# A change to a kernel

A Trainium2 kernel in raw Bass. Each change is traced through the code before it is run; then its result is given, and at the end why.

## The inputs

From the reference program:

~~~python
kernel_name = 'mk_adaln_ffn_d2_seqx_r8_1f5007'
~~~

The reference program's inputs, by name, type and shape:

~~~text
x: float32 [64, 32, 512]
cond_128: float32 [64, 128]
fside_S_0: float32 [32]
L0_cond_weight: float32 [32, 8, 9]
L0_cond_c_weight: float32 [32, 128]
L0_ffn_weight: float32 [512, 512]
L1_cond_W0: float32 [128, 128]
L1_cond_b0: float32 [128]
L1_cond_W1: float32 [128, 128]
L1_cond_b1: float32 [128]
L1_cond_W2: float32 [128, 8]
L1_cond_b2: float32 [8]
L1_cond_weight: float32 [8, 32, 32, 1]
L1_cond_bias_k: float32 [8, 32]
L1_ffn_kernel: bool [512, 512]
L1_ffn_scale: float32 []
~~~

## The kernel

This version passes the check below. Parts that the changes do not touch are left out, as marked.

~~~python
from contextlib import ExitStack
import concourse.bass as bass
from concourse import mybir
P = 128
F32 = mybir.dt.float32
F32R = mybir.dt.float32r
F16 = mybir.dt.float16
U8 = mybir.dt.uint8
ALU = mybir.AluOpType
ACT = mybir.ActivationFunctionType
AX_X = mybir.AxisListType.X
QMAX = 127.0
HALF_BIAS = 1536.0
ROUND = 1.5 * 2.0 ** 23 + 0x6600
TINY = 1.2e-38
def adaln_ffn(nc, x, cond, fside, conv_w, cond_w, ffn0_w, w0, b0, w1, b1, w2, b2, mix_w, mix_b,
              ffn1_w, ffn1_scale, out):
    B, C, L = x.shape
    D = cond.shape[1]
    _, CG, TAPS = conv_w.shape
    G = C // CG
    NK = w2.shape[1]
    NB = P // C
    NT = B // NB
    LC = L // P
    PAD = TAPS // 2
    SH = 2
    MS = (TAPS + 1) // SH
    CH = C // 2
    GH = G // 2
    NR = P // (CH * SH)
    HL = L // SH
    XW = L + 2 * PAD
    OL = P // C
    OH = C // OL
    NQ = B * C // 512
    NX = 2
    NX1 = 6
    NH = 3
    WARM = (7, 3)
    assert D == P and CH * SH == C and NR == 4 and MS * SH == TAPS + 1 and NT == 16 and NQ == 4
    x_rows = x.rearrange("b c l -> (b c) l")
    out_rows = out.rearrange("b c l -> (b c) l")
    with ExitStack() as ctx:
        def sb(name, shape, dt=F32):
            return ctx.enter_context(nc.sbuf_tensor(name, shape, dt))
        def sem(name):
            return ctx.enter_context(nc.semaphore(name))
        ident = sb("ident", [P, P])
        ident_h = sb("ident_h", [P, P], F16)
        ones = sb("ones", [P, P])
        ones_r = sb("ones_r", [2, P], F32R)
        half_col = sb("half_col", [P, 1])
        table_col = sb("table_col", [P, 2])
        group_mask = sb("group_mask", [C, G])
        fold = sb("fold", [C, CH])
        row_mask = sb("row_mask", [P, 2 * NR])
        low_high = sb("low_high", [P, 2])
        ident_p = sb("ident_p", [P, P], F16)
        conv_pad = sb("conv_pad", [C, CG, TAPS + 3])
        conv_spread = sb("conv_spread", [C, SH, MS, G, CG, SH])
        conv_st = sb("conv_st", [P, MS, CH, SH])
        fside_row = sb("fside_row", [1, C])
        fside_rep = sb("fside_rep", [1, C, SH])
        bias_col = sb("bias_col", [P, 2, NT])
        cond_raw = sb("cond_raw", [B, D])
        cond_w_raw = sb("cond_w_raw", [C, D])
        cond_T = sb("cond_T", [D, B])
        cond_wT = sb("cond_wT", [D, C, SH])
        q_raw = sb("q_raw", [P, LC, L])
        q_round = sb("q_round", [P, LC, L])
        q_max = sb("q_max", [P, 3, LC])
        q_inv = sb("q_inv", [P, LC])
        wq = sb("wq", [P, LC, L], F16)
        w_scale = sb("w_scale", [P, L])
        sign_raw = sb("sign_raw", [P, LC, L], U8)
        sign = sb("sign", [P, LC, L], F32R)
        scale_col = sb("scale_col", [P, 1])
# ... lines 79 to 90 left out
        aggb = sb("aggb", [B, 2, C], F32R)
        aggb_row = sb("aggb_row", [2, B * C], F32R)
        aggb_bc = sb("aggb_bc", [P, NT, P])
        mix = sb("mix", [P, NT, P])
        xs = sb("xs", [P, NX, 2, NB, XW])
        ysb = sb("ysb", [P, 4, 2, HL])
        row_max = sb("row_max", [P, 2, 2, 2])
        row_swap = sb("row_swap", [P, 2, 2, 2])
# ... lines 99 to 113 left out
        ps = ctx.enter_context(nc.psum_tensor("ps", [P, 8, 512], F32))
        Y = [ps[:, r, :] for r in range(NR)]
        TURN, ACC, Z, FIN = ps[:, 4, :], ps[:, 5, :], ps[:, 6, :], ps[:, 7, :]
        SMALL = Z
        QTURN = [ACC, TURN]
        warm_set = sem("warm_set"); pads_set = sem("pads_set"); consts_set = sem("consts_set")
        ident_part = sem("ident_part"); ident_ready = sem("ident_ready"); ident_h_ready = sem("ident_h_ready")
        mask_part = sem("mask_part"); mask_ready = sem("mask_ready"); fold_ready = sem("fold_ready"); gelu_table = sem("gelu_table")
        rowm_part = sem("rowm_part"); rowm_ready = sem("rowm_ready"); low_high_ready = sem("low_high_ready")
        mix_zeroed = sem("mix_zeroed"); sign_ready = sem("sign_ready"); pad_zeroed = sem("pad_zeroed")
        cond_in = sem("cond_in"); cond_w_in = sem("cond_w_in"); conv_in = sem("conv_in"); fside_in = sem("fside_in")
        q_in = [sem(f"q_in{a}") for a in range(LC)]
        sign_in = sem("sign_in"); scale_in = sem("scale_in")
# ... lines 127 to 132 left out
        logits_mm = sem("logits_mm"); soft_step = sem("soft_step"); exp_ready = sem("exp_ready")
        att_ready = sem("att_ready"); att_turned = sem("att_turned"); att_copied = sem("att_copied")
        aggb_mm = sem("aggb_mm"); aggb_hi = sem("aggb_hi"); aggb_lo = sem("aggb_lo"); aggb_rows = sem("aggb_rows")
        agg_mm = sem("agg_mm"); agg_copied = sem("agg_copied"); bc_mm = sem("bc_mm"); bc_copied = sem("bc_copied")
        q_maxima = sem("q_maxima"); q_scales = sem("q_scales"); q_floored = sem("q_floored")
        q_inverted = sem("q_inverted"); q_rounded = sem("q_rounded"); q_turned = sem("q_turned")
        wq_ready = sem("wq_ready"); wsc_mm = sem("wsc_mm"); wsc_ready = sem("wsc_ready")
        x_in = [[sem(f"x_in{s}{q}") for q in range(2)] for s in range(NX)]
        xr_in = [sem(f"xr_in{s}") for s in range(4)]
        stored = [sem(f"stored{s}") for s in range(4)]
        conv_done = sem("conv_done"); y_ready = sem("y_ready"); max_done = sem("max_done")
# ... lines 144 to 146 left out
        xq_ready = sem("xq_ready"); ffn0_done = sem("ffn0_done"); delta_ready = sem("delta_ready")
# ... lines 148 to 150 left out
        def need(eng, s, value):
            if value > 0:
                eng.wait_ge(s, value)
        def slot(t):
            return t // 4 % NX
        def mix_block(b, ol):
            return mix[C * b:C * (b + 1), :, C * b + ol:C * (b + 1):OL]
        def agg_block(b, ol):
            return FIN[C * ol:C * (ol + 1), :].rearrange("p (o t b) -> p b t o", o=OH, b=NB)[:, b]
        block = ctx.enter_context(nc.Block())
        @block.sync
        def _(sp):
            def load_x(t):
                need(sp, conv_done, t // 2 - 2 * NX + 1)
                q, h = t // 2 % 2, t % 2
                for s in range(SH):
                    sp.dma_start(xs[64 * h + s:64 * (h + 1):SH, slot(t), q, :, PAD - s:PAD - s + L],
                                 x[NB * t:NB * (t + 1)].rearrange("b c l -> c b l")).then_inc(x_in[slot(t)][q], 16)
            def load_rows(t):
                need(sp, x1_ready, t - 3)
                sp.dma_start(xr[:, t % 4, :], x_rows[P * t:P * (t + 1), :]).then_inc(xr_in[t % 4], 16)
            def store(t):
                sp.wait_ge(res_ready, t + 1)
                sp.dma_start(out_rows[P * t:P * (t + 1), :], res[:, t % 4, :]).then_inc(stored[t % 4], 16)
            sp.wait_ge(pad_zeroed, 1)
            sp.dma_start(conv_pad[:, :, 1:1 + TAPS], conv_w).then_inc(conv_in, 16)
            sp.wait_ge(pads_set, 2)
            load_x(0)
            load_x(1)
            for a in range(LC):
                sp.dma_start(q_raw[:, a, :], ffn0_w[P * a:P * (a + 1), :]).then_inc(q_in[a], 16)
            load_x(2)
            load_x(3)
            load_rows(0)
            sp.dma_start(sign_raw[:], ffn1_w.rearrange("(a p) f -> p a f", p=P)).then_inc(sign_in, 16)
            load_rows(1)
            load_x(4)
            load_x(5)
            load_x(6)
            load_x(7)
            load_rows(2)
            load_rows(3)
            sp.dma_start(scale_col[:], ffn1_scale.partition_broadcast(P)).then_inc(scale_in, 16)
            for t in range(4, NT + 5):
                if t + 4 < NT:
                    load_x(t + 4)
                if t < NT:
                    load_rows(t)
                if 0 <= t - 5 < NT:
                    store(t - 5)
            for s in range(4):
                sp.wait_ge(stored[s], 16 * (NT // 4))
        @block.tensor
        def _(pe):
            def warm(n):
                for _ in range(n):
                    pe.matmul(ACC[:, 0:P], ones[:], ones[:], start=True, stop=True)
            def hidden1():
                pe.wait_ge(w0_in, 16)
                pe.matmul(SMALL[:, 0:B], w0_sb[:], cond_T[:, 0:B], start=True, stop=True).then_inc(h_mm, 1)
            def hidden2():
                pe.wait_ge(h_ready, 1)
                pe.wait_ge(w1_in, 16)
                pe.matmul(SMALL[:, B:2 * B], w1_sb[:], hid[:, 0, :], start=True, stop=True).then_inc(h_mm, 1)
            def logits():
                pe.wait_ge(h_ready, 2)
                pe.wait_ge(w2_in, 16)
                pe.matmul(SMALL[0:B, 2 * B:2 * B + NK], hid[:, 1, :], w2_sb[:], start=True, stop=True)\
                  .then_inc(logits_mm, 1)
            def ffn0_weights(a):
                pe.wait_ge(q_rounded, a + 1)
                need(pe, wq_ready, a - 1)
                for ih in range(2):
                    for p in range(2):
                        first = 4 * P * ih + 2 * p
                        mm = pe.transpose(QTURN[a % 2].bitcast(F16)[:, P * (2 * ih + p):P * (2 * ih + p + 1)],
                                          q_round[:, a, :].bitcast(F16)[:, first:first + 4 * P - 3:4], ident_h[:])
                mm.then_inc(q_turned, 1)
            def ffn0_scales():
                pe.wait_ge(wq_ready, LC)
                for a in range(LC):
                    mm = pe.matmul(TURN[:, P * a:P * (a + 1)], q_max[:, 1, a:a + 1].to_broadcast([P, P]), ident[:],
                                   start=True, stop=True)
                mm.then_inc(wsc_mm, 1)
            def attention():
                pe.wait_ge(att_ready, 1)
                pe.transpose(SMALL[0:NK, 3 * B:4 * B], att[:, 2, :], ident[0:B, 0:B]).then_inc(att_turned, 1)
            def mixing_weights():
                pe.wait_ge(att_copied, 1)
                pe.wait_ge(mixk_in, 16)
                pe.wait_ge(mixb_in, 16)
                pe.matmul(SMALL[0:B, 4 * B:4 * B + C], att_T[:], mixb[:], start=True, stop=True).then_inc(aggb_mm, 1)
                for h in range(OH):
                    mm = pe.matmul(FIN[:, B * h:B * (h + 1)],
                                   mixk[:, OL * h:OL * (h + 1), :].rearrange("k o c -> k (o c)"), att_T[:],
                                   start=True, stop=True)
                mm.then_inc(agg_mm, 1)
            def spread_bias(n, last_turn):
                pe.wait_ge(aggb_rows, 32)
                pe.wait_ge(consts_set, 2)
                need(pe, xq_ready, last_turn + 1)
                pe.matmul(TURN, ones_r[:], aggb_row[:, 512 * n:512 * (n + 1)], start=True, stop=True).then_inc(bc_mm, 1)
            def conv_inputs(n, qs):
                for q in qs:
                    pe.wait_ge(x_in[n % NX][q], 64 * (n // NX + 1))
                need(pe, y_ready, 2 * (4 * n + 2 * qs[0]))
            def conv_step(n, qs, m):
                for r in range(NR):
                    for j in range(NB):
                        mm = pe.matmul(Y[r][C * j:C * (j + 1), HL * qs[0]:HL * (qs[-1] + 1)],
                                       conv_st[C * r:C * (r + 1), m].rearrange("k o p -> k (o p)"),
                                       xs[C * r:C * (r + 1), n % NX, qs[0]:qs[-1] + 1, j, SH * m:SH * m + L - 1:SH],
                                       start=(m == 0), stop=(m == MS - 1), tile_position=(C * r, C * j))
                return mm
# ... lines 265 to 281 left out
            def ffn0_tile(t):
                pe.wait_ge(xq_ready, t + 1)
                need(pe, delta_ready, t)
                for c in range(LC):
                    mm = pe.matmul(ACC, xq[:, t % 2, P * c:P * (c + 1)], wq[:, c, :], start=(c == 0), stop=(c == LC - 1))
                mm.then_inc(ffn0_done, 1)
            def mix_tile(t):
                pe.wait_ge(x1_ready, t + 1)
                need(pe, z_ready, t)
                for c in range(LC):
                    mm = pe.matmul(Z[:, P * c:P * (c + 1)], x1[:, t % NX1, P * c:P * (c + 1)], mix[:, t, :],
                                   start=True, stop=True)
                mm.then_inc(mix_done, 1)
            def ffn1_tile(t):
# ... lines 296 to 300 left out
                for c in range(LC):
                    mm = pe.matmul(FIN, z_lo[:, t % NH, P * c:P * (c + 1)], sign[:, c, :], start=False,
                                   stop=(c == LC - 1))
                mm.then_inc(ffn1_done, 1)
            pe.wait_ge(warm_set, 1)
            warm(WARM[0])
            pe.wait_ge(fold_ready, 1)
            pe.wait_ge(spread_ready, SH * SH)
            for p in range(SH):
                for m in range(MS):
                    for h in range(2):
                        at = CH * (MS * p + m)
                        mm = pe.matmul(FIN[64 * h:64 * (h + 1), at:at + CH],
                                       conv_spread[:, p, m].rearrange("o g c s -> o (g c s)"), fold[:],
                                       start=True, stop=True, tile_position=(0, 64 * h))
            mm.then_inc(conv_turned, 1)
            pe.wait_ge(ident_ready, 1)
            pe.wait_ge(cond_in, 16)
            pe.wait_ge(cond_w_in, 16)
            pe.transpose(TURN[:, 0:B], cond_raw[:], ident[0:B, 0:B])
            pe.transpose(TURN[:, B:B + C], cond_w_raw[:], ident[0:C, 0:C]).then_inc(cond_turned, 1)
            warm(WARM[1])
            pe.wait_ge(cond_copied, 2)
            hidden1()
            conv_inputs(0, [0])
            pe.wait_ge(conv_copied, 1)
            conv_step(0, [0], 0)
            pe.wait_ge(fside_copied, 1)
            for g in range(2):
                for j in range(NB):
                    pe.matmul(FIN[C * j:C * (j + 1), 256 + NT * g:256 + NT * (g + 1)],
                              cond_wT[:, CH * g:CH * (g + 1)].rearrange("d o p -> d (o p)"),
                              cond_T[:, j:B:NB], start=True, stop=False, tile_position=(0, C * j))
                for j in range(NB):
                    mm = pe.matmul(FIN[C * j:C * (j + 1), 256 + NT * g:256 + NT * (g + 1)],
                                   fside_rep[:, CH * g:CH * (g + 1)].rearrange("a o p -> a (o p)"),
                                   ones[0:1, 0:NT], start=False, stop=True, tile_position=(0, C * j))
            mm.then_inc(ctx_ready, 1)
            conv_step(0, [0], 1)
            conv_step(0, [0], 2)
            hidden2()
            conv_step(0, [0], 3)
            conv_step(0, [0], 4).then_inc(conv_done, 1)
            logits()
            conv_inputs(0, [1])
            for m in range(MS):
                mm = conv_step(0, [1], m)
                if m == 2:
                    attention()
            mm.then_inc(conv_done, 1)
            pe.wait_ge(ident_h_ready, 2)
            ffn0_weights(0)
            ffn0_weights(1)
            pe.wait_ge(bias_copied, 1)
            mixing_weights()
            ffn0_weights(2)
            ffn0_weights(3)
            ffn0_scales()
            pe.wait_ge(wsc_ready, 1)
            turn_tile(0)
            ffn0_tile(0)
            turn_tile(1)
            spread_bias(0, 1)
            ffn0_tile(1)
            pe.wait_ge(agg_copied, 2)
            mix_tile(0)
            pe.wait_ge(bc_copied, 1)
            pe.wait_ge(sign_ready, 1)
            for t in range(4, NT + 5):
                if t % 2 == 0 and t < NT:
# ... lines 371 to 380 left out
                    mix_tile(t - 3)
        @block.vector
        def _(dve):
            dve.memset(conv_pad[:], 0.0).then_inc(pad_zeroed, 1)
            dve.memset(xs[:].rearrange("p n q b w -> p (n q b) w")[:, :, 0:PAD], 0.0).then_inc(pads_set, 1)
            dve.memset(xs[:].rearrange("p n q b w -> p (n q b) w")[:, :, PAD + L - 1:XW], 0.0).then_inc(pads_set, 1)
            dve.memset(ones[:], 1.0).then_inc(warm_set, 1)
            dve.memset(ones_r[:].bitcast(F32), 1.0).then_inc(consts_set, 1)
            dve.memset(half_col[:], -HALF_BIAS).then_inc(consts_set, 1)
            def conv_weights():
                dve.wait_ge(ident_ready, 1)
                dve.tensor_tensor(fold[:], ident[0:C, 0:CH], ident[0:C, CH:C], ALU.add).then_inc(fold_ready, 1)
                dve.wait_ge(mask_ready, 1)
                dve.wait_ge(conv_in, 16)
                own = group_mask[:].unsqueeze(1).unsqueeze(3).to_broadcast([C, MS, G, CG])
                for p in range(SH):
                    for s in range(SH):
                        taps = conv_pad[:, :, 1 - p + s:1 - p + s + SH * MS - 1:SH].rearrange("o c m -> o m c")
                        dve.tensor_tensor(conv_spread[:, p, :, :, :, s],
                                          taps.unsqueeze(2).to_broadcast([C, MS, G, CG]), own, ALU.mult)\
                           .then_inc(spread_ready, 1)
            def conv_copy():
                dve.wait_ge(conv_turned, 1)
                dve.tensor_copy(conv_st[:], FIN[:, 0:SH * MS * CH].rearrange("k (p m o) -> k m o p", p=SH, m=MS))\
                   .then_inc(conv_copied, 1)
            def conv_bias():
                dve.wait_ge(ctx_ready, 1)
                dve.tensor_copy(bias_col[:], FIN[:, 256:256 + 2 * NT].rearrange("r (g t) -> r g t", g=2)).then_inc(bias_copied, 1)
            def ffn0_maximum(a):
                dve.wait_ge(q_in[a], 16)
                dve.tensor_reduce(q_max[:, 0, a:a + 1], q_raw[:, a, :], AX_X, ALU.max, apply_absolute_value=True)\
                   .then_inc(q_maxima, 1)
            def ffn0_inverses(h):
                a = slice(2 * h, 2 * h + 2)
                dve.wait_ge(q_maxima, 2 * h + 2)
                dve.tensor_scalar(q_max[:, 2, a], q_max[:, 0, a], 1.0 / QMAX, TINY, ALU.mult, ALU.max).then_inc(q_floored, 1)
                dve.tensor_scalar(q_max[:, 1, a], q_max[:, 0, a], 1.0 / QMAX, None, ALU.mult).then_inc(q_scales, 1)
                dve.wait_ge(q_floored, h + 1)
                dve.reciprocal(q_inv[:, a], q_max[:, 2, a]).then_inc(q_inverted, 1)
            def ffn0_scales():
                dve.wait_ge(wsc_mm, 1)
                dve.tensor_copy(w_scale[:], TURN).then_inc(wsc_ready, 1)
            def softmax_first():
                dve.wait_ge(logits_mm, 1)
                dve.wait_ge(b2_in, 16)
                dve.tensor_tensor(att[:, 0, :], SMALL[0:B, 2 * B:2 * B + NK], b2_rows[:], ALU.add).then_inc(soft_step, 1)
                dve.wait_ge(soft_step, 1)
                dve.tensor_reduce(att_s[:, 0:1], att[:, 0, :], AX_X, ALU.max).then_inc(soft_step, 1)
                dve.wait_ge(soft_step, 2)
                dve.tensor_scalar(att_s[:, 1:2], att_s[:, 0:1], -1.0, None, ALU.mult).then_inc(soft_step, 1)
            def softmax_second():
                dve.wait_ge(exp_ready, 1)
                dve.reciprocal(att_s[:, 3:4], att_s[:, 2:3]).then_inc(soft_step, 1)
                dve.wait_ge(soft_step, 4)
                dve.tensor_scalar(att[:, 2, :], att[:, 1, :], att_s[:, 3:4], None, ALU.mult).then_inc(att_ready, 1)
            def attention_copy():
                dve.wait_ge(att_turned, 1)
                dve.tensor_copy(att_T[:], SMALL[0:NK, 3 * B:4 * B]).then_inc(att_copied, 1)
# ... lines 439 to 444 left out
            def mixing_weights():
                dve.wait_ge(mix_zeroed, 1)
                dve.wait_ge(agg_mm, 1)
                for b in range(NB):
                    last = dve.tensor_copy(mix_block(b, OL - 1), agg_block(b, OL - 1))
                last.then_inc(agg_copied, 1)
            def maxima(t):
                q, h = t // 2 % 2, t % 2
                dve.wait_ge(y_ready, 2 * t + 2)
                need(dve, quant_done, t - 3)
                dve.tensor_reduce(row_max[:, q, h, :], ysb[:, t % 4], AX_X, ALU.max, apply_absolute_value=True)\
                   .then_inc(max_done, 1)
# ... lines 457 to 496 left out
            conv_copy()
            dve.wait_ge(cond_turned, 1)
            dve.tensor_copy(cond_T[:], TURN[:, 0:B]).then_inc(cond_copied, 1)
            dve.tensor_copy(cond_wT[:], TURN[:, B:B + C].unsqueeze(2).to_broadcast([D, C, SH])).then_inc(cond_copied, 1)
            dve.wait_ge(fside_in, 16)
            dve.tensor_copy(fside_rep[:], fside_row[:].unsqueeze(2).to_broadcast([1, C, SH])).then_inc(fside_copied, 1)
            conv_bias()
            ffn0_maximum(0)
            ffn0_maximum(1)
            ffn0_inverses(0)
            softmax_first()
            ffn0_maximum(2)
            softmax_second()
            ffn0_maximum(3)
            ffn0_inverses(1)
            attention_copy()
            dve.wait_ge(rowm_ready, 1)
            dve.tensor_reduce(low_high[:], row_mask[:].rearrange("r (k h) -> r h k", h=2), AX_X, ALU.add)\
               .then_inc(low_high_ready, 1)
            dve.wait_ge(low_high_ready, 1)
            maxima(0)
            maxima(1)
            scales(0, 2)
            mixed_bias()
            mixing_weights()
            ffn0_scales()
            maxima(2)
            maxima(3)
            scales(2, 2)
# ... lines 526 to 540 left out
                    dequantise(t - 2)
        @block.scalar
        def _(act):
            act.dma_start(cond_raw[:], cond).then_inc(cond_in, 16)
            act.dma_start(cond_w_raw[:], cond_w).then_inc(cond_w_in, 16)
            act.dma_start(w0_sb[:], w0).then_inc(w0_in, 16)
            act.dma_start(b0_col[:], b0.rearrange("(c a) -> c a", a=1)).then_inc(b0_in, 16)
            act.dma_start(w1_sb[:], w1).then_inc(w1_in, 16)
            act.dma_start(b1_col[:], b1.rearrange("(c a) -> c a", a=1)).then_inc(b1_in, 16)
            act.wait_ge(consts_set, 2)
            act.activation(table_col[:, 0:1], half_col[:], ACT.Gelu).then_inc(gelu_table, 1)
            def hidden(n, bias_in, bias):
                act.wait_ge(h_mm, n + 1)
                act.wait_ge(bias_in, 16)
                act.activation(hid[:, n, :], SMALL[:, B * n:B * (n + 1)], ACT.Gelu, bias=bias).then_inc(h_ready, 1)
            def ffn0_weights(a):
                act.wait_ge(q_turned, a + 1)
                act.activation(wq[:, :, P * a:P * (a + 1)],
                               QTURN[a % 2].bitcast(F16)[:, 0:L].rearrange("p (c f) -> p c f", c=LC),
                               ACT.Identity, bias=half_col[:, 0:1]).then_inc(wq_ready, 1)
            def exponentials():
                act.wait_ge(soft_step, 3)
                act.activation(att[:, 1, :], att[:, 0, :], ACT.Exp, bias=att_s[:, 1:2],
                               accum_out=att_s[:, 2:3]).then_inc(exp_ready, 1)
            def mixing_weights():
                act.wait_ge(mix_zeroed, 1)
                act.wait_ge(agg_mm, 1)
                for ol in range(OL - 1):
                    for b in range(NB):
                        last = act.activation(mix_block(b, ol), agg_block(b, ol), ACT.Copy)
                last.then_inc(agg_copied, 1)
            def spread_bias(n):
                act.wait_ge(bc_mm, n + 1)
                act.activation(aggb_bc[:, 4 * n:4 * (n + 1), :].rearrange("p t r -> p (t r)"), TURN, ACT.Copy)\
                   .then_inc(bc_copied, 1)
            def convolved(t, g):
                act.wait_ge(conv_done, t // 2 + 1)
                act.wait_ge(bias_copied, 1)
                need(act, quant_done, t - 3)
                act.activation(ysb[:, t % 4, g, :], Y[2 * (t % 2) + g][:, HL * (t // 2 % 2):HL * (t // 2 % 2 + 1)],
                               ACT.Identity, bias=bias_col[:, g, t:t + 1]).then_inc(y_ready, 1)
            def quantised(t):
                act.wait_ge(turn_done, t + 1)
                need(act, ffn0_done, t - 1)
                act.activation(xq[:, t % 2, :], TURN, ACT.Identity, bias=half_col[:, 0:1])\
                   .then_inc(xq_ready, 1)
            def high_part(t):
                act.wait_ge(z_ready, t + 1)
                need(act, ffn1_done, t - NH + 1)
                act.activation(z_hi[:, t % NH, :], z[:, t % 2, :], ACT.Copy).then_inc(hi_ready, 1)
            hidden(0, b0_in, b0_col[:, 0:1])
            hidden(1, b1_in, b1_col[:, 0:1])
            exponentials()
            convolved(0, 0)
            convolved(0, 1)
            convolved(1, 0)
            convolved(1, 1)
            ffn0_weights(0)
            ffn0_weights(1)
            ffn0_weights(2)
            ffn0_weights(3)
            mixing_weights()
            act.wait_ge(aggb_lo, 1)
            for h in range(2):
                act.dma_start(aggb_row[h:h + 1, :].bitcast(F32).rearrange("a (b o) -> a b o", b=B),
                              aggb[:, h, :].bitcast(F32)).then_inc(aggb_rows, 16)
            convolved(2, 0)
            convolved(2, 1)
            quantised(0)
            convolved(3, 0)
            convolved(3, 1)
            quantised(1)
            spread_bias(0)
            for t in range(4, NT + 5):
                if t % 2 == 0:
# ... lines 616 to 630 left out
        def _(pool):
# ... lines 632 to 663 left out
            def quantise(t):
                q, h = t // 2 % 2, t % 2
                pool.wait_ge(cinv_done, t + 1)
                pool.wait_ge(y_ready, 2 * t + 2)
                need(pool, turn_done, t - 3)
                for g in range(2):
                    last = nc.gpsimd.tensor_scalar(rounded[:, t % 4, g, :], ysb[:, t % 4, g, :], c_inv[:, q, h, g:g + 1], ROUND,
                                                   ALU.mult, ALU.add)
                last.then_inc(quant_done, 1)
# ... lines 673 to 682 left out
                  .then_inc(lo_ready, 1)
            quantise(0)
            quantise(1)
            pool.wait_ge(sign_in, 16)
            nc.gpsimd.tensor_scalar(sign[:], sign_raw[:], 2.0, -1.0, ALU.mult, ALU.add).then_inc(sign_ready, 1)
            quantise(2)
            quantise(3)
# ... lines 690 to 699 left out
_INS = ['x', 'cond_128', 'fside_S_0', 'L0_cond_weight', 'L0_cond_c_weight', 'L0_ffn_weight', 'L1_cond_W0',
        'L1_cond_b0', 'L1_cond_W1', 'L1_cond_b1', 'L1_cond_W2', 'L1_cond_b2', 'L1_cond_weight',
        'L1_cond_bias_k', 'L1_ffn_kernel', 'L1_ffn_scale']
def kernel(**inputs):
# ... lines 704 to 709 left out
    for name in _INS:
# ... lines 711 to 716 left out
        args.append(nc.dram_tensor(f"in_{name}_dram", a.shape, _mybir.dt.from_np(a.dtype), kind="ExternalInput").ap())
    out = nc.dram_tensor("out_0_dram", arrays["in_x_dram"].shape, _mybir.dt.float32, kind="ExternalOutput").ap()
# ... lines 719 to 722 left out
~~~

## The check

Each version is built for the chip and then run in the instruction-level simulator with its race detector on. The run must end, and the outputs must be finite and agree with the reference within bounds. A version can fail by a data race, a semaphore race, a deadlock, NaN or inf, wrong values, a read of memory that it has not written, or a refusal by the build. The simulator fills memory that was never written with NaN and refuses most reads of bytes that still belong to an earlier tile.

## Change 1, to the kernel above

~~~diff
--- before.py
+++ after.py
@@ -37,7 +37,7 @@
     NX = 2
     NX1 = 6
     NH = 3
-    WARM = (7, 3)
+    WARM = (9, 3, 4)
     assert D == P and CH * SH == C and NR == 4 and MS * SH == TAPS + 1 and NT == 16 and NQ == 4
     x_rows = x.rearrange("b c l -> (b c) l")
     out_rows = out.rearrange("b c l -> (b c) l")
@@ -50,6 +50,7 @@
         ident_h = sb("ident_h", [P, P], F16)
         ones = sb("ones", [P, P])
         ones_r = sb("ones_r", [2, P], F32R)
+        ones_h = sb("ones_h", [P, 512], F16)
         half_col = sb("half_col", [P, 1])
         table_col = sb("table_col", [P, 2])
         group_mask = sb("group_mask", [C, G])
@@ -57,16 +58,16 @@
         row_mask = sb("row_mask", [P, 2 * NR])
         low_high = sb("low_high", [P, 2])
         ident_p = sb("ident_p", [P, P], F16)
-        conv_pad = sb("conv_pad", [C, CG, TAPS + 3])
+        conv_raw = sb("conv_raw", [C, CG, TAPS])
         conv_spread = sb("conv_spread", [C, SH, MS, G, CG, SH])
         conv_st = sb("conv_st", [P, MS, CH, SH])
         fside_row = sb("fside_row", [1, C])
-        fside_rep = sb("fside_rep", [1, C, SH])
+        fside_rep = sb("fside_rep", [1, 2, NB, CH, SH])
         bias_col = sb("bias_col", [P, 2, NT])
         cond_raw = sb("cond_raw", [B, D])
         cond_w_raw = sb("cond_w_raw", [C, D])
         cond_T = sb("cond_T", [D, B])
-        cond_wT = sb("cond_wT", [D, C, SH])
+        cond_wT = sb("cond_wT", [D, 2, NB, CH, SH])
         q_raw = sb("q_raw", [P, LC, L])
         q_round = sb("q_round", [P, LC, L])
         q_max = sb("q_max", [P, 3, LC])
@@ -92,6 +93,7 @@
         aggb_row = sb("aggb_row", [2, B * C], F32R)
         aggb_bc = sb("aggb_bc", [P, NT, P])
         mix = sb("mix", [P, NT, P])
+        agg_sb = sb("agg_sb", [P, OH * B])
         xs = sb("xs", [P, NX, 2, NB, XW])
         ysb = sb("ysb", [P, 4, 2, HL])
         row_max = sb("row_max", [P, 2, 2, 2])
@@ -116,11 +118,13 @@
         TURN, ACC, Z, FIN = ps[:, 4, :], ps[:, 5, :], ps[:, 6, :], ps[:, 7, :]
         SMALL = Z
         QTURN = [ACC, TURN]
+        WSC = ps[:, 2:4, 256:512]
+        IDLE = ps[:, 0, 256:512]
         warm_set = sem("warm_set"); pads_set = sem("pads_set"); consts_set = sem("consts_set")
         ident_part = sem("ident_part"); ident_ready = sem("ident_ready"); ident_h_ready = sem("ident_h_ready")
         mask_part = sem("mask_part"); mask_ready = sem("mask_ready"); fold_ready = sem("fold_ready"); gelu_table = sem("gelu_table")
         rowm_part = sem("rowm_part"); rowm_ready = sem("rowm_ready"); low_high_ready = sem("low_high_ready")
-        mix_zeroed = sem("mix_zeroed"); sign_ready = sem("sign_ready"); pad_zeroed = sem("pad_zeroed")
+        mix_zeroed = sem("mix_zeroed"); sign_ready = sem("sign_ready"); spread_zeroed = sem("spread_zeroed")
         cond_in = sem("cond_in"); cond_w_in = sem("cond_w_in"); conv_in = sem("conv_in"); fside_in = sem("fside_in")
         q_in = [sem(f"q_in{a}") for a in range(LC)]
         sign_in = sem("sign_in"); scale_in = sem("scale_in")
@@ -133,11 +137,11 @@
         logits_mm = sem("logits_mm"); soft_step = sem("soft_step"); exp_ready = sem("exp_ready")
         att_ready = sem("att_ready"); att_turned = sem("att_turned"); att_copied = sem("att_copied")
         aggb_mm = sem("aggb_mm"); aggb_hi = sem("aggb_hi"); aggb_lo = sem("aggb_lo"); aggb_rows = sem("aggb_rows")
-        agg_mm = sem("agg_mm"); agg_copied = sem("agg_copied"); bc_mm = sem("bc_mm"); bc_copied = sem("bc_copied")
+        agg_mm = sem("agg_mm"); agg_copied = sem("agg_copied"); agg_in = sem("agg_in"); bc_mm = sem("bc_mm"); bc_copied = sem("bc_copied")
         q_maxima = sem("q_maxima"); q_scales = sem("q_scales"); q_floored = sem("q_floored")
         q_inverted = sem("q_inverted"); q_rounded = sem("q_rounded"); q_turned = sem("q_turned")
         wq_ready = sem("wq_ready"); wsc_mm = sem("wsc_mm"); wsc_ready = sem("wsc_ready")
-        x_in = [[sem(f"x_in{s}{q}") for q in range(2)] for s in range(NX)]
+        x_in = [[[sem(f"x_in{s}{q}{h}") for h in range(2)] for q in range(2)] for s in range(NX)]
         xr_in = [sem(f"xr_in{s}") for s in range(4)]
         stored = [sem(f"stored{s}") for s in range(4)]
         conv_done = sem("conv_done"); y_ready = sem("y_ready"); max_done = sem("max_done")
@@ -155,45 +159,66 @@
             return t // 4 % NX
         def mix_block(b, ol):
             return mix[C * b:C * (b + 1), :, C * b + ol:C * (b + 1):OL]
-        def agg_block(b, ol):
-            return FIN[C * ol:C * (ol + 1), :].rearrange("p (o t b) -> p b t o", o=OH, b=NB)[:, b]
+        def agg_block(b, ol, src=FIN):
+            return src[C * ol:C * (ol + 1), :].rearrange("p (o t b) -> p b t o", o=OH, b=NB)[:, b]
+        def load_shift(eng, t, s):
+            q, h = t // 2 % 2, t % 2
+            eng.dma_start(xs[64 * h + s:64 * (h + 1):SH, slot(t), q, :, PAD - s:PAD - s + L],
+                          x[NB * t:NB * (t + 1)].rearrange("b c l -> c b l")).then_inc(x_in[slot(t)][q][h], 16)
         block = ctx.enter_context(nc.Block())
         @block.sync
         def _(sp):
-            def load_x(t):
+            def load_x(t, s):
                 need(sp, conv_done, t // 2 - 2 * NX + 1)
-                q, h = t // 2 % 2, t % 2
-                for s in range(SH):
-                    sp.dma_start(xs[64 * h + s:64 * (h + 1):SH, slot(t), q, :, PAD - s:PAD - s + L],
-                                 x[NB * t:NB * (t + 1)].rearrange("b c l -> c b l")).then_inc(x_in[slot(t)][q], 16)
+                load_shift(sp, t, s)
             def load_rows(t):
                 need(sp, x1_ready, t - 3)
                 sp.dma_start(xr[:, t % 4, :], x_rows[P * t:P * (t + 1), :]).then_inc(xr_in[t % 4], 16)
             def store(t):
                 sp.wait_ge(res_ready, t + 1)
                 sp.dma_start(out_rows[P * t:P * (t + 1), :], res[:, t % 4, :]).then_inc(stored[t % 4], 16)
-            sp.wait_ge(pad_zeroed, 1)
-            sp.dma_start(conv_pad[:, :, 1:1 + TAPS], conv_w).then_inc(conv_in, 16)
             sp.wait_ge(pads_set, 2)
-            load_x(0)
-            load_x(1)
+            load_x(0, 0)
+            load_x(0, 1)
             for a in range(LC):
+                if a == 2:
+                    sp.wait_ge(x_in[0][0][0], 32)
                 sp.dma_start(q_raw[:, a, :], ffn0_w[P * a:P * (a + 1), :]).then_inc(q_in[a], 16)
-            load_x(2)
-            load_x(3)
+            sp.wait_ge(q_in[0], 16)
+            load_x(2, 0)
+            sp.wait_ge(q_in[1], 16)
+            load_x(2, 1)
+            sp.wait_ge(q_in[2], 16)
+            load_x(3, 0)
+            sp.wait_ge(q_in[3], 16)
+            load_x(3, 1)
+            sp.wait_ge(x_in[0][1][0], 32)
             load_rows(0)
             sp.dma_start(sign_raw[:], ffn1_w.rearrange("(a p) f -> p a f", p=P)).then_inc(sign_in, 16)
+            sp.wait_ge(x_in[0][1][1], 32)
             load_rows(1)
-            load_x(4)
-            load_x(5)
-            load_x(6)
-            load_x(7)
+            sp.dma_start(scale_col[:], ffn1_scale.partition_broadcast(P)).then_inc(scale_in, 16)
+            sp.wait_ge(xr_in[0], 16)
+            load_x(4, 0)
+            sp.wait_ge(sign_in, 16)
+            load_x(4, 1)
+            sp.wait_ge(xr_in[1], 16)
+            load_x(5, 0)
+            load_x(5, 1)
+            sp.wait_ge(x_in[1][0][0], 32)
             load_rows(2)
             load_rows(3)
-            sp.dma_start(scale_col[:], ffn1_scale.partition_broadcast(P)).then_inc(scale_in, 16)
+            sp.wait_ge(x_in[1][0][1], 32)
+            load_x(6, 0)
+            sp.wait_ge(xr_in[2], 16)
+            load_x(6, 1)
+            sp.wait_ge(xr_in[3], 16)
+            load_x(7, 0)
+            load_x(7, 1)
             for t in range(4, NT + 5):
                 if t + 4 < NT:
-                    load_x(t + 4)
+                    load_x(t + 4, 0)
+                    load_x(t + 4, 1)
                 if t < NT:
                     load_rows(t)
                 if 0 <= t - 5 < NT:
@@ -202,9 +227,9 @@
                 sp.wait_ge(stored[s], 16 * (NT // 4))
         @block.tensor
         def _(pe):
-            def warm(n):
+            def warm(n, out):
                 for _ in range(n):
-                    pe.matmul(ACC[:, 0:P], ones[:], ones[:], start=True, stop=True)
+                    pe.matmul(out, ones_h[:, 0:P], ones_h[:, 0:out.shape[-1]], start=True, stop=True)
             def hidden1():
                 pe.wait_ge(w0_in, 16)
                 pe.matmul(SMALL[:, 0:B], w0_sb[:], cond_T[:, 0:B], start=True, stop=True).then_inc(h_mm, 1)
@@ -227,9 +252,10 @@
                                           q_round[:, a, :].bitcast(F16)[:, first:first + 4 * P - 3:4], ident_h[:])
                 mm.then_inc(q_turned, 1)
             def ffn0_scales():
-                pe.wait_ge(wq_ready, LC)
+                pe.wait_ge(q_scales, 2)
                 for a in range(LC):
-                    mm = pe.matmul(TURN[:, P * a:P * (a + 1)], q_max[:, 1, a:a + 1].to_broadcast([P, P]), ident[:],
+                    mm = pe.matmul(WSC[:, a // 2, P * (a % 2):P * (a % 2 + 1)],
+                                   q_max[:, 1, a:a + 1].to_broadcast([P, P]), ident[:],
                                    start=True, stop=True)
                 mm.then_inc(wsc_mm, 1)
             def attention():
@@ -247,12 +273,16 @@
                 mm.then_inc(agg_mm, 1)
             def spread_bias(n, last_turn):
                 pe.wait_ge(aggb_rows, 32)
-                pe.wait_ge(consts_set, 2)
-                need(pe, xq_ready, last_turn + 1)
-                pe.matmul(TURN, ones_r[:], aggb_row[:, 512 * n:512 * (n + 1)], start=True, stop=True).then_inc(bc_mm, 1)
+                pe.wait_ge(consts_set, 3)
+                if n == 0:
+                    pe.wait_ge(agg_copied, 3)
+                else:
+                    pe.wait_ge(xq_ready, last_turn + 1)
+                pe.matmul(FIN if n == 0 else TURN, ones_r[:], aggb_row[:, 512 * n:512 * (n + 1)], start=True, stop=True).then_inc(bc_mm, 1)
             def conv_inputs(n, qs):
                 for q in qs:
-                    pe.wait_ge(x_in[n % NX][q], 64 * (n // NX + 1))
+                    for h in range(2):
+                        pe.wait_ge(x_in[n % NX][q][h], 32 * (n // NX + 1))
                 need(pe, y_ready, 2 * (4 * n + 2 * qs[0]))
             def conv_step(n, qs, m):
                 for r in range(NR):
@@ -303,66 +333,68 @@
                                    stop=(c == LC - 1))
                 mm.then_inc(ffn1_done, 1)
             pe.wait_ge(warm_set, 1)
-            warm(WARM[0])
+            warm(WARM[0], ACC)
             pe.wait_ge(fold_ready, 1)
             pe.wait_ge(spread_ready, SH * SH)
             for p in range(SH):
                 for m in range(MS):
-                    for h in range(2):
-                        at = CH * (MS * p + m)
-                        mm = pe.matmul(FIN[64 * h:64 * (h + 1), at:at + CH],
-                                       conv_spread[:, p, m].rearrange("o g c s -> o (g c s)"), fold[:],
-                                       start=True, stop=True, tile_position=(0, 64 * h))
+                    at = CH * (MS * p + m)
+                    mm = pe.matmul(FIN[0:2 * C, at:at + CH], conv_spread[:, p, m].rearrange("o g c s -> o (g c s)"), fold[:],
+                                   start=True, stop=True)
             mm.then_inc(conv_turned, 1)
             pe.wait_ge(ident_ready, 1)
             pe.wait_ge(cond_in, 16)
             pe.wait_ge(cond_w_in, 16)
             pe.transpose(TURN[:, 0:B], cond_raw[:], ident[0:B, 0:B])
             pe.transpose(TURN[:, B:B + C], cond_w_raw[:], ident[0:C, 0:C]).then_inc(cond_turned, 1)
-            warm(WARM[1])
-            pe.wait_ge(cond_copied, 2)
+            warm(WARM[1], ACC)
+            pe.wait_ge(conv_copied, 2)
+            conv_inputs(0, [0])
+            conv_step(0, [0], 0)
+            pe.wait_ge(cond_copied, 3)
             hidden1()
-            conv_inputs(0, [0])
-            pe.wait_ge(conv_copied, 1)
-            conv_step(0, [0], 0)
-            pe.wait_ge(fside_copied, 1)
+            conv_step(0, [0], 1)
+            pe.wait_ge(fside_copied, 2)
             for g in range(2):
-                for j in range(NB):
-                    pe.matmul(FIN[C * j:C * (j + 1), 256 + NT * g:256 + NT * (g + 1)],
-                              cond_wT[:, CH * g:CH * (g + 1)].rearrange("d o p -> d (o p)"),
-                              cond_T[:, j:B:NB], start=True, stop=False, tile_position=(0, C * j))
-                for j in range(NB):
-                    mm = pe.matmul(FIN[C * j:C * (j + 1), 256 + NT * g:256 + NT * (g + 1)],
-                                   fside_rep[:, CH * g:CH * (g + 1)].rearrange("a o p -> a (o p)"),
-                                   ones[0:1, 0:NT], start=False, stop=True, tile_position=(0, C * j))
+                at = 256 + B * g
+                pe.matmul(FIN[:, at:at + B],
+                          cond_wT[:, g].rearrange("d j o p -> d (j o p)"),
+                          cond_T[:], start=True, stop=False)
+                mm = pe.matmul(FIN[:, at:at + B],
+                               fside_rep[:, g].rearrange("a j o p -> a (j o p)"),
+                               ones[0:1, 0:B], start=False, stop=True)
             mm.then_inc(ctx_ready, 1)
-            conv_step(0, [0], 1)
             conv_step(0, [0], 2)
+            conv_step(0, [0], 3)
             hidden2()
-            conv_step(0, [0], 3)
             conv_step(0, [0], 4).then_inc(conv_done, 1)
-            logits()
-            conv_inputs(0, [1])
-            for m in range(MS):
-                mm = conv_step(0, [1], m)
-                if m == 2:
-                    attention()
-            mm.then_inc(conv_done, 1)
             pe.wait_ge(ident_h_ready, 2)
             ffn0_weights(0)
+            logits()
+            warm(WARM[2], IDLE)
             ffn0_weights(1)
+            warm(WARM[2], IDLE)
+            ffn0_scales()
+            ffn0_weights(2)
+            warm(WARM[2], IDLE)
+            ffn0_weights(3)
+            attention()
             pe.wait_ge(bias_copied, 1)
+            conv_inputs(0, [1])
+            pe.wait_ge(wsc_ready, 1)
+            conv_step(0, [1], 0)
             mixing_weights()
-            ffn0_weights(2)
-            ffn0_weights(3)
-            ffn0_scales()
-            pe.wait_ge(wsc_ready, 1)
+            conv_step(0, [1], 1)
+            conv_step(0, [1], 2)
+            pe.wait_ge(wq_ready, LC)
             turn_tile(0)
+            conv_step(0, [1], 3)
+            conv_step(0, [1], 4).then_inc(conv_done, 1)
             ffn0_tile(0)
             turn_tile(1)
+            ffn0_tile(1)
+            pe.wait_ge(agg_copied, 3)
             spread_bias(0, 1)
-            ffn0_tile(1)
-            pe.wait_ge(agg_copied, 2)
             mix_tile(0)
             pe.wait_ge(bc_copied, 1)
             pe.wait_ge(sign_ready, 1)
@@ -381,10 +413,11 @@
                     mix_tile(t - 3)
         @block.vector
         def _(dve):
-            dve.memset(conv_pad[:], 0.0).then_inc(pad_zeroed, 1)
             dve.memset(xs[:].rearrange("p n q b w -> p (n q b) w")[:, :, 0:PAD], 0.0).then_inc(pads_set, 1)
             dve.memset(xs[:].rearrange("p n q b w -> p (n q b) w")[:, :, PAD + L - 1:XW], 0.0).then_inc(pads_set, 1)
-            dve.memset(ones[:], 1.0).then_inc(warm_set, 1)
+            dve.memset(ones_h[:], 1.0).then_inc(warm_set, 1)
+            dve.memset(conv_spread[:].rearrange("o p m g c s -> o (p m g c s)"), 0.0).then_inc(spread_zeroed, 1)
+            dve.memset(ones[:], 1.0).then_inc(consts_set, 1)
             dve.memset(ones_r[:].bitcast(F32), 1.0).then_inc(consts_set, 1)
             dve.memset(half_col[:], -HALF_BIAS).then_inc(consts_set, 1)
             def conv_weights():
@@ -392,20 +425,28 @@
                 dve.tensor_tensor(fold[:], ident[0:C, 0:CH], ident[0:C, CH:C], ALU.add).then_inc(fold_ready, 1)
                 dve.wait_ge(mask_ready, 1)
                 dve.wait_ge(conv_in, 16)
-                own = group_mask[:].unsqueeze(1).unsqueeze(3).to_broadcast([C, MS, G, CG])
+                dve.wait_ge(spread_zeroed, 1)
                 for p in range(SH):
                     for s in range(SH):
-                        taps = conv_pad[:, :, 1 - p + s:1 - p + s + SH * MS - 1:SH].rearrange("o c m -> o m c")
-                        dve.tensor_tensor(conv_spread[:, p, :, :, :, s],
-                                          taps.unsqueeze(2).to_broadcast([C, MS, G, CG]), own, ALU.mult)\
+                        ms = [m for m in range(MS) if 0 <= SH * m + s - p < TAPS]
+                        first = SH * ms[0] + s - p
+                        taps = conv_raw[:, :, first:first + SH * len(ms) - 1:SH].rearrange("o c m -> o m c")
+                        own = group_mask[:].unsqueeze(1).unsqueeze(3).to_broadcast([C, len(ms), G, CG])
+                        dve.tensor_tensor(conv_spread[:, p, ms[0]:ms[-1] + 1, :, :, s],
+                                          taps.unsqueeze(2).to_broadcast([C, len(ms), G, CG]), own, ALU.mult)\
                            .then_inc(spread_ready, 1)
             def conv_copy():
                 dve.wait_ge(conv_turned, 1)
-                dve.tensor_copy(conv_st[:], FIN[:, 0:SH * MS * CH].rearrange("k (p m o) -> k m o p", p=SH, m=MS))\
-                   .then_inc(conv_copied, 1)
+                for h in range(2):
+                    dve.tensor_copy(conv_st[64 * h:64 * (h + 1)],
+                                    FIN[0:2 * C, 0:SH * MS * CH].rearrange("k (p m o) -> k m o p", p=SH, m=MS))\
+                       .then_inc(conv_copied, 1)
             def conv_bias():
                 dve.wait_ge(ctx_ready, 1)
-                dve.tensor_copy(bias_col[:], FIN[:, 256:256 + 2 * NT].rearrange("r (g t) -> r g t", g=2)).then_inc(bias_copied, 1)
+                for j in range(NB):
+                    rows = slice(C * j, C * (j + 1))
+                    last = dve.tensor_copy(bias_col[rows], FIN[rows, 256:256 + 2 * B].rearrange("r (g t j) -> r j g t", g=2, j=NB)[:, j])
+                last.then_inc(bias_copied, 1)
             def ffn0_maximum(a):
                 dve.wait_ge(q_in[a], 16)
                 dve.tensor_reduce(q_max[:, 0, a:a + 1], q_raw[:, a, :], AX_X, ALU.max, apply_absolute_value=True)\
@@ -419,7 +460,7 @@
                 dve.reciprocal(q_inv[:, a], q_max[:, 2, a]).then_inc(q_inverted, 1)
             def ffn0_scales():
                 dve.wait_ge(wsc_mm, 1)
-                dve.tensor_copy(w_scale[:], TURN).then_inc(wsc_ready, 1)
+                dve.tensor_copy(w_scale[:].rearrange("p (h f) -> p h f", h=2), WSC).then_inc(wsc_ready, 1)
             def softmax_first():
                 dve.wait_ge(logits_mm, 1)
                 dve.wait_ge(b2_in, 16)
@@ -497,29 +538,34 @@
             conv_copy()
             dve.wait_ge(cond_turned, 1)
             dve.tensor_copy(cond_T[:], TURN[:, 0:B]).then_inc(cond_copied, 1)
-            dve.tensor_copy(cond_wT[:], TURN[:, B:B + C].unsqueeze(2).to_broadcast([D, C, SH])).then_inc(cond_copied, 1)
+            for g in range(2):
+                own = TURN[:, B + CH * g:B + CH * (g + 1)]
+                dve.tensor_copy(cond_wT[:, g],
+                                own.unsqueeze(1).unsqueeze(3).to_broadcast([D, NB, CH, SH])).then_inc(cond_copied, 1)
             dve.wait_ge(fside_in, 16)
-            dve.tensor_copy(fside_rep[:], fside_row[:].unsqueeze(2).to_broadcast([1, C, SH])).then_inc(fside_copied, 1)
+            for g in range(2):
+                own = fside_row[:, CH * g:CH * (g + 1)]
+                dve.tensor_copy(fside_rep[:, g], own.unsqueeze(1).unsqueeze(3).to_broadcast([1, NB, CH, SH])).then_inc(fside_copied, 1)
             conv_bias()
-            ffn0_maximum(0)
-            ffn0_maximum(1)
-            ffn0_inverses(0)
-            softmax_first()
-            ffn0_maximum(2)
-            softmax_second()
-            ffn0_maximum(3)
-            ffn0_inverses(1)
-            attention_copy()
             dve.wait_ge(rowm_ready, 1)
             dve.tensor_reduce(low_high[:], row_mask[:].rearrange("r (k h) -> r h k", h=2), AX_X, ALU.add)\
                .then_inc(low_high_ready, 1)
             dve.wait_ge(low_high_ready, 1)
+            ffn0_maximum(0)
+            ffn0_maximum(1)
+            ffn0_inverses(0)
+            ffn0_maximum(2)
+            ffn0_maximum(3)
+            ffn0_inverses(1)
+            softmax_first()
             maxima(0)
             maxima(1)
+            ffn0_scales()
             scales(0, 2)
+            softmax_second()
+            attention_copy()
             mixed_bias()
             mixing_weights()
-            ffn0_scales()
             maxima(2)
             maxima(3)
             scales(2, 2)
@@ -541,13 +587,17 @@
                     dequantise(t - 2)
         @block.scalar
         def _(act):
+            act.dma_start(conv_raw[:], conv_w).then_inc(conv_in, 16)
+            act.wait_ge(pads_set, 2)
+            load_shift(act, 1, 0)
+            load_shift(act, 1, 1)
             act.dma_start(cond_raw[:], cond).then_inc(cond_in, 16)
             act.dma_start(cond_w_raw[:], cond_w).then_inc(cond_w_in, 16)
             act.dma_start(w0_sb[:], w0).then_inc(w0_in, 16)
             act.dma_start(b0_col[:], b0.rearrange("(c a) -> c a", a=1)).then_inc(b0_in, 16)
             act.dma_start(w1_sb[:], w1).then_inc(w1_in, 16)
             act.dma_start(b1_col[:], b1.rearrange("(c a) -> c a", a=1)).then_inc(b1_in, 16)
-            act.wait_ge(consts_set, 2)
+            act.wait_ge(consts_set, 3)
             act.activation(table_col[:, 0:1], half_col[:], ACT.Gelu).then_inc(gelu_table, 1)
             def hidden(n, bias_in, bias):
                 act.wait_ge(h_mm, n + 1)
@@ -565,13 +615,13 @@
             def mixing_weights():
                 act.wait_ge(mix_zeroed, 1)
                 act.wait_ge(agg_mm, 1)
-                for ol in range(OL - 1):
-                    for b in range(NB):
-                        last = act.activation(mix_block(b, ol), agg_block(b, ol), ACT.Copy)
+                act.activation(agg_sb[0:2 * C], FIN[0:2 * C], ACT.Copy).then_inc(agg_in, 1)
+                for b in range(NB):
+                    last = act.activation(mix_block(b, OL - 2), agg_block(b, OL - 2), ACT.Copy)
                 last.then_inc(agg_copied, 1)
             def spread_bias(n):
                 act.wait_ge(bc_mm, n + 1)
-                act.activation(aggb_bc[:, 4 * n:4 * (n + 1), :].rearrange("p t r -> p (t r)"), TURN, ACT.Copy)\
+                act.activation(aggb_bc[:, 4 * n:4 * (n + 1), :].rearrange("p t r -> p (t r)"), FIN if n == 0 else TURN, ACT.Copy)\
                    .then_inc(bc_copied, 1)
             def convolved(t, g):
                 act.wait_ge(conv_done, t // 2 + 1)
@@ -590,26 +640,22 @@
                 act.activation(z_hi[:, t % NH, :], z[:, t % 2, :], ACT.Copy).then_inc(hi_ready, 1)
             hidden(0, b0_in, b0_col[:, 0:1])
             hidden(1, b1_in, b1_col[:, 0:1])
-            exponentials()
             convolved(0, 0)
             convolved(0, 1)
+            ffn0_weights(0)
             convolved(1, 0)
             convolved(1, 1)
-            ffn0_weights(0)
             ffn0_weights(1)
             ffn0_weights(2)
+            exponentials()
             ffn0_weights(3)
+            quantised(0)
             mixing_weights()
-            act.wait_ge(aggb_lo, 1)
-            for h in range(2):
-                act.dma_start(aggb_row[h:h + 1, :].bitcast(F32).rearrange("a (b o) -> a b o", b=B),
-                              aggb[:, h, :].bitcast(F32)).then_inc(aggb_rows, 16)
+            quantised(1)
             convolved(2, 0)
             convolved(2, 1)
-            quantised(0)
             convolved(3, 0)
             convolved(3, 1)
-            quantised(1)
             spread_bias(0)
             for t in range(4, NT + 5):
                 if t % 2 == 0:
@@ -683,6 +729,16 @@
                   .then_inc(lo_ready, 1)
             quantise(0)
             quantise(1)
+            pool.wait_ge(mix_zeroed, 1)
+            pool.wait_ge(agg_in, 1)
+            for ol in range(OL - 2):
+                for b in range(NB):
+                    last = nc.gpsimd.tensor_copy(mix_block(b, ol), agg_block(b, ol, agg_sb))
+            last.then_inc(agg_copied, 1)
+            pool.wait_ge(aggb_lo, 1)
+            for h in range(2):
+                pool.dma_start(aggb_row[h:h + 1, :].bitcast(F32).rearrange("a (b o) -> a b o", b=B),
+                               aggb[:, h, :].bitcast(F32)).then_inc(aggb_rows, 16)
             pool.wait_ge(sign_in, 16)
             nc.gpsimd.tensor_scalar(sign[:], sign_raw[:], 2.0, -1.0, ALU.mult, ALU.add).then_inc(sign_ready, 1)
             quantise(2)
~~~

### Trace

1. The hunks, in order.
 - `WARM` gets a third count, 4. New `ones_h` is f16. `conv_raw` replaces `conv_pad`. `fside_rep` and `cond_wT` gain an NB axis, and `agg_sb` is added.
 - `WSC = ps[:, 2:4, 256:512]` is banks 2 and 3. `IDLE = ps[:, 0, 256:512]` is bank 0. `spread_zeroed` and `agg_in` are new, and `x_in` splits by half.
 - Sync: loads are spaced by waits. Tiles' shifts go through `load_shift`, and tile 1 moves to the scalar queue.
 - Tensor: warm matmuls take an output. Scales go to `WSC`, conv weights become 64 columns wide, each bias matmul covers 128 rows, and the prologue is reordered with three `warm(WARM[2], IDLE)`.
 - Vector: the spread is zeroed and partly filled, there are two weight copies, the bias is copied per block, and the order changes.
 - Scalar: new DMAs, order changed, `agg_sb` copy. Pool: two mix blocks, then the `aggb_row` DMAs.

2. Shapes: C=32, NB=4, CH=16, G groups, TAPS=9, MS=5, LC=4, L=512, B=64, OL=4, OH=8.

3. Does the conv weight spread keep its taps? The old index for (p,s,m) was 2m+s-p after the pad offset. New: p=0,s=0 gives m 0..4, first 0. p=0,s=1 gives m 0..3, first 1. p=1,s=0 gives m 1..4, first 2-1=1. p=1,s=1 gives m 0..4, first 0. The slice 1:1+8-1:2 has 4 taps (1,3,5,7). The slots left out are taps 9 and -1. They are zeroed by the memset behind `dve.wait_ge(spread_zeroed, 1)`. This closes.

4. Are both conv weight halves filled? `FIN[0:2 * C, at:at + CH]` is 64 rows, at from 0 to 144. `conv_copy` copies rows 0:64 to `conv_st[0:64]` and `conv_st[64:128]`, with two increments. The tensor engine waits `conv_copied` 2. The old two tile positions gave the same content. This closes.

5. Bias columns: g=0 at 256:320, g=1 at 320:384, above the weights at 0:160. Column t*4+j holds cond row 4t+j. The copy takes rows 32j with index j, matching the old `cond_T[:, j:B:NB]`. `ctx_ready` orders the read. Counts `cond_copied` 3 (1+2) and `fside_copied` 2 match. `ones[0:1, 0:B]` is filled by a memset ahead of the fside copies on the in-order vector queue. The scales matmul no longer uses `ones`. Nothing wrong in the values.

6. `x_in[s][q][h]`: two shifts of 16 make 32 per round, and `32 * (n // NX + 1)` agrees. Tile 1 has q=0, h=1, issued on scalar after `pads_set` 2. Sync's `x_in[0][0][0] >= 32` concerns tile 0 only, `x_in[0][1][0]` tile 2, `x_in[0][1][1]` tile 3, and `x_in[1][0][0]` tile 4. All are full counts. This closes.

7. Prologue cycle? PE `attention()` waits `att_ready`, which needs `softmax_second`, behind `maxima(1)` (`y_ready` 4) and `ffn0_scales` (`wsc_mm`) on vector. Scalar does the four `convolved` calls before `ffn0_weights(1)`, so `y_ready` 4 arrives. `wsc_mm` is issued before `attention`. `exponentials` waits `soft_step` 3, from `softmax_first` ahead of `maxima`. `conv_inputs(0, [1])` wants `y_ready` 4, met. `turn_tile(0)` precedes scalar `quantised(0)`, and `mixing_weights` on the PE precedes it too. Pool's `agg_in` comes after `quantised(0)`. `agg_copied` gathers scalar, vector and pool, 3. The body of `turn_tile` and `scales` is left out. No cycle in what is printed.

8. FIN sharing: scalar reads rows 0:64 then block OL-2=2 (rows 64:96), and vector reads rows 96:128. These are different quadrants. `spread_bias(0)` writes FIN after `agg_copied` 3, which covers all readers. The scalar reads it after `bc_mm`. `ffn1_tile` writes FIN later; the printed `pe.wait_ge(bc_copied, 1)` precedes the loop. This closes.

9. Now bank 0. PE sequence: `conv_step(0, [0], 4).then_inc(conv_done, 1)`, `ident_h_ready` 2, `ffn0_weights(0)`, `logits()`, `warm(WARM[2], IDLE)`. Scalar sequence: `hidden(1)`, then `convolved(0, 0)`, which waits `conv_done` 1 and `bias_copied` 1 and reads `Y[0][:, 0:256]`, bank 0, all four quadrants. The question is what orders the four warm matmuls into bank 0 after that read.

10. Waits on the PE before the first warm: `q_rounded` 1, `need(pe, wq_ready, -1)` which emits nothing, and `h_ready` 2 and `w2_in` in `logits`. `h_ready` 2 is raised by `hidden(1)`, just before `convolved(0, 0)` on the scalar queue. `q_rounded` follows `ffn0_inverses(0)`, which depends on the q loads and on vector order past `conv_bias`, not on `y_ready`. `conv_done` points from the PE to the reader, so it orders the conv only, not later writes. Nothing links `y_ready` to the warm.

11. The second warm follows `ffn0_weights(1)`: `need(wq_ready, 0)` is empty, so it is again unguarded. The third follows `ffn0_weights(2)` with `wq_ready` 1, and scalar raises that after both `convolved(0, *)`. So the third is ordered and the first two are not.

12. Are disjoint columns enough? The Trainium skill's page "PSUM — Partial Sum Buffer" states that two engines on one bank and quadrant collide whatever the columns, with a TensorE write against a ScalarE read among the measured pairs. The kernel guards its own conv by bank as well: `need(pe, y_ready, 2 * (4 * n + 2 * qs[0]))` gives 4 for qs=[1], though columns 256:512 do not overlap the reads of 0:256.

13. Banks 2 and 3 repeat this. `ffn0_scales` on the PE waits only `pe.wait_ge(q_scales, 2)`, then writes `WSC`. `convolved(1, 0)` and `convolved(1, 1)` read banks 2 and 3, columns 0:256, on scalar. `q_scales` 2 comes from vector's maxima of the weights, which precede `maxima(0)`, so no `y_ready` is implied. `ffn0_weights(1)` before it brings none. Unordered. The later vector read of `WSC` is behind `y_ready` 4 and `wsc_mm`, and `conv_step(0, [1], 0)` is behind `wsc_ready`. That side closes.

14. Operands: `ones_h` f16 for both sides, 256 columns for IDLE, 128 for ACC, within one bank. Pool reads `agg_sb` in SBUF, not PSUM. `act.activation` writes `agg_sb[0:64]`, and pool reads blocks 0 and 1, the same 64 rows, after `agg_in`. Legal.

15. Weighing: the values and counts trace through. The faults found are the unguarded PE writes into bank 0 (`IDLE`) and banks 2 and 3 (`WSC`) against scalar reads of the same banks. The bank 0 one comes first in program order. Whether the accesses meet in time depends on the q loads, but no semaphore orders them, and a detector that works from order should report it. The expected outcome is a PSUM bank conflict. The remaining doubt is whether disjoint columns in one bank are reported.

Verdict before the run: it fails with a data race (chance of passing: 27 in 100).

### Result

The version failed with a data race.

~~~text
PsumBankConflict: PSUM bank conflict (core 0): Activation READ(ps) and the earlier PE WRITE(ps) both use PSUM bank 0, partitions 0-31, and nothing orders them: the earlier instruction is PE instruction #119 and engine Activation is only synchronized with PE instructions through #110.
Prior Instruction I-321 :  PE Matmult out=[dt.float32@ps_set+256:[[4096, 128], [1, 256]]] in=[dt.float16@ones_h_set:[[512, 128], [1, 256]], dt.float16@ones_h_set:[[512, 128], [1, 128]]] start_tensor_calc=True stop_tensor_calc=True tile_size=(128, 128) tile_position=(0, 0) 
Current Instruction I-1864 : ACT Activation wait:S[bias_copied]>=1 out=[dt.float32@ysb_set:[[2048, 128], [1, 256]]] in=[dt.float32@ps_set:[[4096, 128], [1, 256]], dt.float32@bias_col_set:[[32, 128], [1, 1]], 1, 0] func=ActivationFunctionType.Identity  update:S[y_ready]++1
~~~

## Trying a fix

Step 10 found this: PE #119, I-321, is a `warm(WARM[2], IDLE)` matmul into bank 0, and I-1864 is `convolved(0, 0)` reading that bank before raising `y_ready`. Step 13 names the same missing order for `WSC`, banks 2 and 3.

~~~diff
--- before.py
+++ after.py
@@ -254,4 +254,5 @@
             def ffn0_scales():
                 pe.wait_ge(q_scales, 2)
+                pe.wait_ge(y_ready, 4)
                 for a in range(LC):
                     mm = pe.matmul(WSC[:, a // 2, P * (a % 2):P * (a % 2 + 1)],
@@ -372,4 +373,5 @@
             ffn0_weights(0)
             logits()
+            pe.wait_ge(y_ready, 1)
             warm(WARM[2], IDLE)
             ffn0_weights(1)
~~~

Count 1 puts every `IDLE` write after the bank 0 read; count 4 puts `WSC` after the reads of banks 2 and 3. Scalar reaches count 4 once `q_turned` is 1, which PE raises before either wait, so no cycle appears. The further increments follow on the same scalar queue. The remaining risk is a second fault behind the first, in the reordered prologue or in left-out bodies such as `turn_tile`, `scales` and `mixed_bias`. Chance of passing: 77 in 100.

The patched version failed with a data race.

~~~text
RaceCondition: Serialization hazard (Pool instruction with Q7 core 2 writing SBUF partitions 32-47 then Pool instruction with Q7 core 0 writing SBUF partitions 32-47): the earlier instruction is Pool instruction #29 and engine Pool is only synchronized with Pool instructions through #27 when the current instruction issues; two Q7 cores both reading, or both writing, the same 16 SBUF partitions at the same time can corrupt data and hang the Pool engine (seen on trn2 hardware). Make the Pool engine wait for the earlier instruction's completion before it issues the current one.
Earlier instruction:
[cut]
~~~

### A second try, on top of the first

The bank conflict is gone, and a fault that it hid shows. The instruction text is cut, so names rest on the code. Core 2 writes partitions 32-47 in a 128-row operation, likely #29, the second `tensor_scalar` of `quantise(1)`. Core 0 writes them in `mix_block(1, 0)`, whose operand starts at partition 32. `agg_in` follows `quantised(0)`, likely behind only `quantise(0)`, which fits #27. The added Pool copies set this off. They need `quant_done` 2, raised by the last operation of `quantise(1)`. The copies all start at multiples of 32, so cores 0 and 1 keep their parity among them. The 128-row `sign` operation afterwards has the same slip: core 2 meets partitions 32-47 that core 0 read and wrote. Only `agg_copied` carries the copies' completion, and count 3 includes it.

~~~diff
--- before.py
+++ after.py
@@ -734,4 +734,5 @@
             pool.wait_ge(mix_zeroed, 1)
             pool.wait_ge(agg_in, 1)
+            pool.wait_ge(quant_done, 2)
             for ol in range(OL - 2):
                 for b in range(NB):
@@ -743,4 +744,5 @@
                                aggb[:, h, :].bitcast(F32)).then_inc(aggb_rows, 16)
             pool.wait_ge(sign_in, 16)
+            pool.wait_ge(agg_copied, 3)
             nc.gpsimd.tensor_scalar(sign[:], sign_raw[:], 2.0, -1.0, ALU.mult, ALU.add).then_inc(sign_ready, 1)
             quantise(2)
~~~

Both changes of core mapping, into the copies and out of them, now have a completion wait. `quant_done` 2 comes from instructions already issued on Pool. `agg_copied` 3 also needs the scalar and vector copies, neither of which waits for the later `sign` operation in printed lines, so no cycle is seen. The left-out `mixed_bias` and Pool bodies could still hold a dependency or another hazard, which keeps some doubt. Chance of passing: 80 in 100.

The patched version passed the check.

The pass confirms that the patched order holds in the check; no chip ran it. The two patches together cure the bank and Q7-core hazards, not just their reports. They give up overlap between the moved PE writes and the scalar reads, and between `quantise(1)` and the Pool copies. `agg_copied` 3 also waits for scalar and vector copies, more than the Q7 hazard needs. The second try's link from `agg_in` back to `quantise(0)` runs through `turn_done`, which `quantised(0)` waits for and which is raised in left-out lines, so that link is inferred. No run tested count 4 or the wait before `sign` alone.

## Why change 1 failed

Two rules decide. The Trainium skill's PSUM page keys a conflict by bank and 32-partition quadrant, whatever the columns. Before the change `warm` wrote only `ACC`, and the scales went to `TURN` after `wq_ready` reached `LC`.

The second rule concerns Pool. A compute instruction counts its Q7 cores from its operand's start partition, so one block of 16 partitions can belong to different cores in successive instructions. Before the change these mixing blocks were copied by the scalar engine, so that change of mapping did not arise here.

Actual overlap is not shown.

The trace in hindsight. Steps 9 to 12 decided the first failure. The result settles the doubt in step 15: disjoint columns in one bank are reported.

Step 14 calls the Pool reads of `agg_sb` legal after checking the memory and `agg_in`. It does not compare start partitions with the neighbouring 128-row Pool instructions, and the second failure lay there. It also gives 128 columns for `ACC`. `warm(WARM[0], ACC)` passes the whole `ps[:, 5, :]`, so `ones_h[:, 0:out.shape[-1]]` is 512 columns wide. That still fits one bank and does not bear on either fault.

Step 1 says that the conv weights "become 64 columns wide". The operand `conv_spread[:, p, m]` was 64 columns wide before as well; the change drops the second matmul of each pair, at `tile_position=(0, 64 * h)`, and this bears on neither fault.

Step 5 is false in a side remark: "The scales matmul no longer uses `ones`". It never did; before and after, its operands are `q_max[:, 1, a:a + 1].to_broadcast([P, P])` and `ident[:]`.

Step 13 holds by the printed waits, and the patched version closes it with `pe.wait_ge(y_ready, 4)`. No run shows that pair failing.

Step 10, and step 13 through `ffn0_weights(1)`, take `q_rounded` to be free of `y_ready`, though the lines that raise it are left out; the first message bears out the missing order for bank 0. Step 7 leaned on the left-out bodies of `turn_tile` and `scales`; the pass shows no deadlock in the patched version.

To carry over. When filler or relocated matmuls are pointed at unused columns of a PSUM bank, list every read and write of that bank and quadrant by the scalar and vector engines, and find the semaphore wait that orders each one before or after the new write.
